# Embedding convolution, sine-feature attention and a top-1 expert feed-forward network

A Trainium2 kernel in raw Bass, and a series of changes to it. Each change is traced through the code, then its result is given.

The kernel takes 128 tiles of 128 tokens in groups of eight and runs convolution, feature, attention and expert stages as a software pipeline with lags 0 to 3, so one iteration works on up to four different groups. Five engine programs run side by side: the tensor engine fills eight PSUM banks, the scalar and vector engines empty them into SBUF, Pool gathers rows, takes inverse roots and sums expert outputs, and the sync queue loads data. Inside the pipeline every use of a bank is a named job; `full` counts fills and `free` counts releases, and `jobs_before` turns a job and an iteration into the count to wait for. Many steps that depend on each other within one engine go through `Chain`, which increments a semaphore and waits on it after each step. The first four iterations and the last few are unrolled, with a hardware loop in between.

## The inputs

The reference program's inputs, by name, type and shape:

~~~text
x: int32 [64, 256]
L0_tok_emb: float32 [50257, 64]
L0_tok_W: float32 [64, 64, 9]
L0_tok_b: float32 [64]
L0_attn_kw1: float32 [64, 64]
L0_attn_kb1: float32 [64]
L0_attn_kw2: float32 [32, 64]
L0_attn_kb2: float32 [32]
L0_attn_qw1: float32 [64, 64]
L0_attn_qb1: float32 [64]
L0_attn_qw2: float32 [32, 64]
L0_attn_qb2: float32 [32]
L0_attn_vw: float32 [64, 64]
L0_attn_vb: float32 [64]
L0_ffn_W1: float32 [64, 256]
L0_ffn_b1: float32 [256]
L0_ffn_Wg: float32 [256, 8]
L0_ffn_bg: float32 [8]
L0_ffn_Wd: float32 [8, 256, 64]
L0_ffn_bd: float32 [8, 64]
~~~

## The kernel

This version passes the check below. Parts that the changes do not touch are left out, as marked.

~~~python
import numpy as np
import concourse.bass as bass
from concourse import mybir
from contextlib import ExitStack
fp32 = mybir.dt.float32
fp32r = mybir.dt.float32r
int32 = mybir.dt.int32
ALU = mybir.AluOpType
ACT = mybir.ActivationFunctionType
AX = mybir.AxisListType.X
P = 128
BATCH, SEQ = 64, 256
D = 64
VOCAB, KSIZE = 50257, 9
REACH = KSIZE // 2
PHASES = 32
HIDDEN, EXPERTS = 256, 8
EPS = 1e-5
TOKENS = BATCH * SEQ
TILES = TOKENS // P
GT = 8
GROUPS = TILES // GT
HALF = GT // 2 * P
WINDOW = KSIZE * D
BLOCKS = (WINDOW + P - 1) // P
EDGE = 2 * REACH
LAST_START = VOCAB - KSIZE
WIN_COLS = WINDOW + 2 * EDGE + 1
TAIL = WIN_COLS - (BLOCKS - 1) * P
PI_BELOW = float(np.nextafter(np.float32(np.pi), np.float32(0)))
LAG_CONV, LAG_FEATURES, LAG_ATTEND, LAG_FFN = 0, 1, 2, 3
ITERATIONS = GROUPS + LAG_FFN
BANK_JOBS = {
# ... lines 34 to 44 left out
BANK_OF = {job: bank for bank, jobs in BANK_JOBS.items() for job, _ in jobs}
def jobs_before(job, i, groups):
    jobs = BANK_JOBS[BANK_OF[job]]
    count, reached = 0, False
    for name, lag in jobs:
        reached = reached or name == job
        if isinstance(i, int):
            count += min(max(i - lag, 0), groups)
            if not reached and 0 <= i - lag < groups:
                count += 1
        else:
            count += -lag + (0 if reached else 1)
    return count if isinstance(i, int) else i * len(jobs) + count
class Chain:
    def __init__(self, engine, sem, group, steps, done=0):
        self.engine, self.sem, self.base, self.steps, self.n = engine, sem, group * steps, steps, done
    def __call__(self, instruction):
        self.n += 1
        instruction.then_inc(self.sem, 1)
        self.engine.wait_ge(self.sem, self.base + self.n)
    def end(self):
        assert self.n == self.steps
def over_last(ap, n):
    return ap.unsqueeze(2).broadcast_to([ap.shape[0], ap.shape[1], n])
def build(nc, x, emb, conv_w, conv_b, kw1, kb1, kw2, kb2, qw1, qb1, qw2, qb2, vw, vb,
# ... lines 70 to 72 left out
    with ExitStack() as ctx:
        def sb(name, shape, dt=fp32):
            return ctx.enter_context(nc.sbuf_tensor(name, shape, dt))
        def sem(name):
            return ctx.enter_context(nc.semaphore(name))
# ... lines 78 to 103 left out
        phase_q_b = sb("phase_q_b", [P, 1])
        v_b = sb("v_b", [P, D])
        up_b = sb("up_b", [P, 2])
        gate_b = sb("gate_b", [P, 1])
        fold = sb("fold", [P, 1])
        sin_scale = sb("sin_scale", [P, 1])
        sin_shift = sb("sin_shift", [P, 1])
        minus_half = sb("minus_half", [P, GT])
        x_rows = sb("x_rows", [P, P], int32)
        x_float = sb("x_float", [P, P])
# ... lines 114 to 133 left out
        feature_q = sb("feature_q", [P, 2, HALF])
        value_hi = sb("value_hi", [P, GT, D])
        value = sb("value", [P, GT, D])
        attn = sb("attn", [P, 2, 2, 3 * P])
        retrieved = sb("retrieved", [P, HALF])
# ... lines 139 to 142 left out
        top = sb("top", [P, GT])
        below = sb("below", [P, GT, EXPERTS])
        ranked = sb("ranked", [P, GT, EXPERTS])
        first = sb("first", [P, GT])
        chosen = sb("chosen", [P, GT, EXPERTS])
        exps = sb("exps", [P, GT, EXPERTS])
        total = sb("total", [P, GT])
        top_prob = sb("top_prob", [P, GT])
        weight = sb("weight", [P, 2 * GT, EXPERTS])
        weight_ch = sb("weight_ch", [GT * EXPERTS, P])
        picked = sb("picked", [P, GT, EXPERTS * D])
        down_raw = picked[:, 0:2, :]
        add4 = sb("add4", [P, 2, 4 * D])
        add2 = sb("add2", [P, 2, 2 * D])
        expert_out = sb("expert_out", [P, GT, D])
        base = sb("base", [P, GT, D])
        result = sb("result", [P, GT, D])
        carrier = sb("carrier", [P, 1])
        carried = sb("carried", [P, 1])
        warm = sb("warm", [P, 1])
        bank = [ctx.enter_context(nc.psum_tensor(f"bank{b}", [P, 512], fp32)) for b in range(8)]
        full = [sem(f"bank{b}_full") for b in range(8)]
        free = [sem(f"bank{b}_free") for b in range(8)]
        s_x = sem("s_x")
        s_conv_w = sem("s_conv_w")
        s_edge_rows = sem("s_edge_rows")
        s_loads = sem("s_loads")
        s_const = sem("s_const")
        s_row_const = sem("s_row_const")
        s_ident = sem("s_ident")
        s_zero = sem("s_zero")
        s_norm = sem("s_norm")
        s_sqrt = sem("s_sqrt")
        s_setup_pe = sem("s_setup_pe")
        s_x_float = sem("s_x_float")
        s_edge_cols = sem("s_edge_cols")
        s_edge_diff = sem("s_edge_diff")
# ... lines 180 to 188 left out
        split_hi = sem("split_hi")
        value_part = sem("value_part")
        wait_carried = sem("wait_carried")
        split_ready = sem("split_ready")
# ... lines 193 to 201 left out
        LN_STEPS, SOFT_STEPS, ADD_STEPS, SETUP_STEPS = 8, 6, 8, 10
        ZEROED, CONSTS_EARLY, CONSTS, LOADS = 6, 7, 9, 38
        block = ctx.enter_context(nc.Block())
        def emit(body):
            def program(eng):
                lead = LAG_FFN + 1
                for i in range(lead):
                    body(eng, i)
                if groups - 1 > lead:
                    with eng.Fori(lead, groups - 1) as i:
                        body(eng, i)
                for i in range(max(groups - 1, lead), iterations):
                    body(eng, i)
            return program
        def runs(i, lag):
            return not isinstance(i, int) or 0 <= i - lag < groups
        def windows_first(i):
            return isinstance(i, int) and i < LAG_FFN
        def wait_full(eng, job, i):
            eng.wait_ge(full[BANK_OF[job]], jobs_before(job, i, groups) + 1)
        def wait_free(eng, job, i):
            n = jobs_before(job, i, groups)
            if not isinstance(n, int) or n > 0:
                eng.wait_ge(free[BANK_OF[job]], n)
        def wait_taken(eng, job, i):
            eng.wait_ge(free[BANK_OF[job]], jobs_before(job, i, groups) + 1)
        def tiles_of(ap, g):
            return ap[:, bass.ds(g * GT, GT), :]
        def by_half(b):
            return bank[b][:, :].rearrange("p (s h d) -> p h s d", h=2, d=D)
        @block.sync
        def _(sp):
            n_rows = tiles
            sp.dma_start(x_rows[0:n_rows, :], x.rearrange("(t p) -> t p", p=P)[0:n_rows, :]).then_inc(s_x, 16)
            k = EDGE + KSIZE
            sp.dma_start(edge_rows[0:EDGE, :], emb[0:1, :].broadcast_to([EDGE, D])).then_inc(s_edge_rows, 16)
            sp.dma_start(edge_rows[EDGE:k, :], emb[0:KSIZE, :]).then_inc(s_edge_rows, 16)
            sp.dma_start(edge_rows[k:k + KSIZE, :], emb[LAST_START:VOCAB, :]).then_inc(s_edge_rows, 16)
            sp.dma_start(edge_rows[k + KSIZE:2 * k, :],
                         emb[VOCAB - 1:VOCAB, :].broadcast_to([EDGE, D])).then_inc(s_edge_rows, 16)
            whole = (BLOCKS - 1) * P
            sp.dma_start(conv_wt[:, 0:BLOCKS - 1, :],
# ... lines 244 to 260 left out
            def column(v):
                return v.rearrange("(p a) -> p a", a=1)
# ... lines 263 to 271 left out
            def store(eng, i):
                if runs(i, LAG_FFN):
                    g = i - LAG_FFN
                    eng.wait_ge(result_ready, g + 1)
                    dst = out.rearrange("(t p) d -> p t d", p=P)[:, bass.ds(g * GT, GT), :]
                    eng.dma_start(dst, result[:, :, :]).then_inc(stored, 16)
# ... lines 278 to 280 left out
        def _(pool):
            G = nc.gpsimd
# ... lines 283 to 295 left out
            G.memset(window[:, :, WIN_COLS - 1:WIN_COLS], 1.0).then_inc(s_const, 1)
            G.memset(minus_half[:, :], -0.5).then_inc(s_const, 1)
            G.memset(weight[:, :, :], 0.0).then_inc(s_const, 1)
            G.memset(feature_q[:, :, :], 0.0).then_inc(s_const, 1)
# ... lines 300 to 325 left out
            def inverse_root(eng, s, g):
                eng.wait_ge(chain_ln[s], g * LN_STEPS + 6)
                G.tensor_tensor(rstd[s][:, :], variance[s][:, :], minus_half[:, :], ALU.pow)\
                    .then_inc(rstd_ready[s], 1)
            def body(eng, i):
# ... lines 331 to 333 left out
                def add_pair(pair, before_last=None):
                    two = slice(2 * pair, 2 * pair + 2)
                    wait_taken(eng, f"expert{2 * pair + 1}", i)
                    chain(G.tensor_tensor(add4[:, :, :], picked[:, two, 0:4 * D], picked[:, two, 4 * D:8 * D],
                                          ALU.add))
                    chain(G.tensor_tensor(add2[:, :, :], add4[:, :, 0:2 * D], add4[:, :, 2 * D:4 * D], ALU.add))
                    last = G.tensor_tensor(expert_out[:, two, :], add2[:, :, 0:D], add2[:, :, D:2 * D], ALU.add)
                    if pair == GT // 2 - 1:
                        last.then_inc(expert_sum, 1)
# ... lines 343 to 346 left out
                if more:
                    gather(eng, i + 1, 1, i)
                if ffn:
                    add_pair(0)
                    add_pair(1)
                if runs(i, LAG_CONV):
                    inverse_root(eng, 1, i)
                if ffn:
                    add_pair(2)
                    add_pair(3)
                    chain.end()
                    eng.wait_ge(expert_sum, g + 1)
                    wait_taken(eng, "down_bias", i)
                    if not isinstance(g, int) or g > 0:
                        eng.wait_ge(stored, 16 * g)
                    G.tensor_tensor(result[:, :, :], expert_out[:, :, :], base[:, :, :], ALU.add)\
                        .then_inc(result_ready, 1)
            emit(body)(pool)
        @block.scalar
        def _(sc):
            S = nc.scalar
# ... lines 368 to 372 left out
            def copy_out(eng, dst, job, i):
                wait_full(eng, job, i)
                S.activation(dst, bank[BANK_OF[job]][:, :], ACT.Copy).then_inc(free[BANK_OF[job]], 1)
            def copy_window(eng, n, i):
                half, k = divmod(n, BLOCKS)
                rows = P if k < BLOCKS - 1 else TAIL
                job = f"window{n}"
                wait_full(eng, job, i)
                S.activation(window_t[0:rows, k, half * HALF:(half + 1) * HALF], bank[BANK_OF[job]][0:rows, :],
                             ACT.Copy).then_inc(free[BANK_OF[job]], 1)
            def body(eng, i):
                conv, features, attend, ffn = (runs(i, lag) for lag in
                                               (LAG_CONV, LAG_FEATURES, LAG_ATTEND, LAG_FFN))
                def halves(ap, half):
                    return ap[:, half * HALF:(half + 1) * HALF]
                def windows(*which):
                    for n in which:
                        if conv:
                            copy_window(eng, n, i)
                def later_windows(*which):
                    if not windows_first(i):
                        windows(*which)
                if isinstance(i, int) and i == LAG_FEATURES:
                    eng.wait_ge(s_loads, 16 * LOADS)
                if windows_first(i):
                    windows(*range(2 * BLOCKS))
                if ffn:
                    g = i - LAG_FFN
                    for half in range(2):
                        copy_out(eng, halves(normed_t[2], half), f"ffn_in{half}", i)
                if ffn:
                    for n in range(4):
                        half, part = divmod(n, 2)
                        job = f"up{n}"
                        if n == 2:
                            later_windows(0, 1)
                        wait_full(eng, job, i)
                        S.activation(act[:, part, half * HALF:(half + 1) * HALF], bank[BANK_OF[job]][:, :],
                                     ACT.Gelu, bias=up_b[:, part:part + 1]).then_inc(free[BANK_OF[job]], 1)
                else:
                    later_windows(0, 1)
                later_windows(2)
                if features:
                    for half in range(2):
                        copy_out(eng, halves(normed_t[1], half), f"attn_in{half}", i)
                if attend:
                    copy_out(eng, retrieved[:, :], "retrieved", i)
                if features:
                    for half in range(2):
                        job = f"hidden{half}"
                        wait_full(eng, job, i)
                        S.activation(halves(hidden, half), bank[BANK_OF[job]][:, :],
                                     ACT.Tanh, bias=hidden_b[:, 0:1]).then_inc(free[BANK_OF[job]], 1)
                later_windows(3)
                if ffn:
                    S.activation(warm[:, :], sin_shift[:, :], ACT.Exp)
                    wait_full(eng, "gate", i)
                    S.activation(logits_ch[:, :], bank[4][:, :], ACT.Identity, bias=gate_b[:, 0:1])\
                        .then_inc(free[4], 1)
                later_windows(4, 5)
                if ffn:
                    eng.wait_ge(chain_soft, g * SOFT_STEPS + 2)
                    S.activation(exps[:, :, :], below[:, :, :], ACT.Exp).then_inc(exps_ready, 1)
                later_windows(6, 7, 8, 9)
                if ffn:
                    wait_full(eng, "weights_ch", i)
                    S.activation(weight_ch[:, :], bank[3][0:GT * EXPERTS, 0:P], ACT.Copy).then_inc(free[3], 1)
                if features:
                    for s, bias in (("k", phase_k_b), ("q", phase_q_b)):
                        job = f"phase_{s}"
                        wait_full(eng, job, i)
                        S.activation(turn[s][:, :], bank[BANK_OF[job]][:, :], ACT.Tanh, bias=bias[:, 0:1])\
                            .then_inc(free[BANK_OF[job]], 1)
                    def sine(dst, s, rows):
                        S.activation(dst, folded[s][rows, :], ACT.Sin, scale=sin_scale[rows, 0:1],
                                     bias=sin_shift[rows, 0:1]).then_inc(feature_ready, 1)
                    g = i - LAG_FEATURES
                    eng.wait_ge(folded_ready, 2 * g + 1)
                    sine(feature_k[:, :], "k", slice(0, P))
                    eng.wait_ge(folded_ready, 2 * g + 2)
                    for half in range(2):
                        rows = slice(half * D, (half + 1) * D)
                        sine(feature_q[rows, half, :], "q", rows)
                S.activation(warm[:, :], sin_shift[:, :], ACT.Gelu)
                if conv:
                    copy_out(eng, conv_ch[:, :], "conv", i)
                    wait_full(eng, "conv_tok", i)
                    S.activation(tiles_of(h_all, i).rearrange("p (h s) d -> p h s d", h=2), by_half(3),
                                 ACT.Copy).then_inc(free[3], 1)
            emit(body)(sc)
        @block.vector
        def _(dve):
            V = nc.vector
            link = Chain(dve, chain_setup, 0, SETUP_STEPS)
            for q in range(4):
                rows = slice(32 * q, 32 * q + 32)
                cosine = q % 2 == 0
                V.memset(fold[rows, :], -1.0 if cosine else 1.0).then_inc(s_row_const, 1)
# ... lines 471 to 478 left out
            link(V.tensor_copy(x_edge[:, 0:tiles], bank[6][:, 0:tiles]))
            link(V.tensor_scalar(x_start_f[:, 0:tiles], x_edge[:, 0:tiles], float(-REACH), 0.0, ALU.add, ALU.max))
            link(V.tensor_scalar(x_start_f[:, 0:tiles], x_start_f[:, 0:tiles], float(LAST_START), None, ALU.min))
            link(V.tensor_copy(x_start[:, 0:tiles], x_start_f[:, 0:tiles]))
            def prepare_starts(g):
                V.tensor_copy(start8[:, :], x_start[:, bass.ds(g * GT, GT)]).then_inc(gather_ready, 1)
            def prepare_edges(g):
                V.tensor_tensor(window[:, :, WINDOW:WINDOW + 2 * EDGE],
                                over_last(x_edge[:, bass.ds(g * GT, GT)], 2 * EDGE),
                                edge_ids[:, :].unsqueeze(1).broadcast_to([P, GT, 2 * EDGE]),
                                ALU.is_equal).then_inc(window_cols, 1)
# ... lines 490 to 508 left out
            def split_feature_weights():
                dve.wait_ge(s_loads, 16 * LOADS)
                link(V.tensor_copy(kq_hi[:, :], kq_raw[:, :]))
                V.tensor_tensor(kq_lo[:, :], kq_raw[:, :], kq_hi[:, :].bitcast(fp32), ALU.subtract)\
                    .then_inc(s_weights_ready, 1)
                link(V.tensor_copy(v_parts[:, 0:D], v_raw[:, 0:D]))
                V.tensor_copy(v_parts[:, 2 * D:4 * D], v_raw[:, D:3 * D]).then_inc(s_weights_ready, 1)
                V.tensor_tensor(v_parts[:, D:2 * D], v_raw[:, 0:D], v_parts[:, 0:D].bitcast(fp32), ALU.subtract)\
                    .then_inc(s_weights_ready, 1)
            def split_ffn_weights():
                link(V.tensor_copy(up_hi[:, :], up_raw[:, :]))
                V.tensor_tensor(up_lo[:, :], up_raw[:, :], up_hi[:, :].bitcast(fp32), ALU.subtract)\
                    .then_inc(s_weights_ready, 1)
                for c in range(2):
                    link(V.tensor_copy(down_hi[:, c, :], down_raw[:, c, :]))
                    V.tensor_tensor(down_lo[:, c, :], down_raw[:, c, :], down_hi[:, c, :].bitcast(fp32),
                                    ALU.subtract).then_inc(s_weights_ready, 1)
                link.end()
            def norm_centre(eng, s, g):
                chain = Chain(eng, chain_ln[s], g, LN_STEPS)
                h = tiles_of(h_all, g)
                chain(V.tensor_reduce(sums[s][:, :], h, axis=AX, op=ALU.add))
                chain(V.tensor_scalar(neg_mean[s][:, :], sums[s][:, :], -1.0 / D, None, ALU.mult))
                chain(V.tensor_tensor(centred[s][:, :, :], h, over_last(neg_mean[s][:, :], D), ALU.add))
                return chain
            def norm_variance(s, chain):
                chain(V.tensor_tensor(squares[:, :, :], centred[s][:, :, :], centred[s][:, :, :], ALU.mult))
                chain(V.tensor_reduce(sums[s][:, :], squares[:, :, :], axis=AX, op=ALU.add))
                chain(V.tensor_scalar(variance[s][:, :], sums[s][:, :], 1.0 / D, EPS, ALU.mult, ALU.add))
            def norm_apply(eng, s, g):
                chain = Chain(eng, chain_ln[s], g, LN_STEPS, done=6)
                eng.wait_ge(rstd_ready[s], g + 1)
                chain(V.tensor_tensor(squares[:, :, :], centred[s][:, :, :], over_last(rstd[s][:, :], D), ALU.mult))
                hi, lo = normed[s][:, :, 0, :], normed[s][:, :, 1, :]
                chain(V.tensor_copy(hi.bitcast(fp32r), squares[:, :, :]))
                V.tensor_tensor(lo, squares[:, :, :], hi, ALU.subtract).then_inc(normed_ready[s], 1)
                chain.end()
            def expert(eng, t, i):
                job = f"expert{t}"
                g = i - LAG_FFN
                if t == 0:
                    eng.wait_ge(weight_ready, g + 1)
                    if not isinstance(g, int) or g > 0:
                        eng.wait_ge(expert_sum, g)
                wait_full(eng, job, i)
                V.tensor_tensor(picked[:, t, :].rearrange("p (e d) -> p e d", e=EXPERTS),
                                bank[BANK_OF[job]][:, :].rearrange("p (e d) -> p e d", e=EXPERTS),
                                over_last(weight[:, t, :], D), ALU.mult).then_inc(free[BANK_OF[job]], 1)
            def body(eng, i):
                conv, features, attend, ffn = (runs(i, lag) for lag in
                                               (LAG_CONV, LAG_FEATURES, LAG_ATTEND, LAG_FFN))
                def picks(*which):
                    for t in which:
                        if ffn:
                            expert(eng, t, i)
                def mask_scores(seq, part):
                    cols, at = (SEQ, 0) if part == "early" else (P, SEQ)
                    job = f"scores{seq}_{part}"
                    b = BANK_OF[job]
                    wait_full(eng, job, i)
                    V.tensor_tensor(attn[:, seq, :, at:at + cols],
                                    bank[b][:, 0:2 * cols].rearrange("p (h c) -> p h c", h=2),
                                    mask[:, at:at + cols].unsqueeze(1).broadcast_to([P, 2, cols]),
                                    ALU.mult).then_inc(free[b], 1)
                def values():
                    if features:
                        for n in range(2):
                            job = f"value{n}"
                            wait_full(eng, job, i)
                            parts = bank[BANK_OF[job]][:, :].rearrange("p (t a d) -> p t a d", t=4, a=2)
                            four = slice(4 * n, 4 * n + 4)
                            V.tensor_tensor(value_hi[:, four, :], parts[:, :, 0, :],
                                            v_b[:, :].unsqueeze(1).broadcast_to([P, 4, D]), ALU.add)\
                                .then_inc(value_part, 1)
                            eng.wait_ge(value_part, 2 * (i - LAG_FEATURES) + n + 1)
                            V.tensor_tensor(value[:, four, :], value_hi[:, four, :], parts[:, :, 1, :], ALU.add)\
                                .then_inc(free[BANK_OF[job]], 1)
                def act_part(ap, n):
                    half, part = divmod(n, 2)
                    return ap[:, part, half * HALF:(half + 1) * HALF]
                def split_high(*which):
                    for n in which:
                        if ffn:
                            wait_taken(eng, f"up{n}", i)
                            V.tensor_copy(act_part(act_hi, n), act_part(act, n)).then_inc(split_hi, 1)
                def split_low(*which):
                    for n in which:
                        if ffn:
                            eng.wait_ge(split_hi, (i - LAG_FFN) * 4 + n + 1)
                            V.tensor_tensor(act_part(act_lo, n), act_part(act, n), act_part(act_hi, n).bitcast(fp32),
                                            ALU.subtract).then_inc(split_ready, 1)
                if attend:
                    mask_scores(0, "early")
                if runs(i + 1, LAG_CONV):
                    eng.wait_ge(gathered[1], 64 * (i + 1))
                    prepare_starts(i + 1)
                if isinstance(i, int) and i == LAG_FEATURES:
                    split_feature_weights()
                if features:
                    norm_apply(eng, 1, i - LAG_FEATURES)
                if isinstance(i, int) and i == LAG_FEATURES:
                    split_ffn_weights()
                if attend:
                    mask_scores(0, "late")
                    mask_scores(1, "early")
                    mask_scores(1, "late")
                split_high(0, 1)
                split_low(0)
                split_high(2)
                split_low(1)
                split_high(3)
                split_low(2)
                if not ffn:
                    values()
                if attend:
                    wait_full(eng, "retrieved_tok", i)
                    h = tiles_of(h_all, i - LAG_ATTEND).rearrange("p (h s) d -> p h s d", h=2)
                    V.tensor_tensor(h, h, by_half(3), ALU.add).then_inc(free[3], 1)
                    wait_taken(eng, "retrieved_tok", i)
                split_low(3)
                if attend:
                    ln = norm_centre(eng, 2, i - LAG_ATTEND)
                if ffn:
                    g = i - LAG_FFN
                    wait_full(eng, "gate_tok", i)
                    chain = Chain(eng, chain_soft, g, SOFT_STEPS)
                    logits = by_half(5)[:, :, :, 0:EXPERTS]
                    chain(V.tensor_reduce(top[:, :].rearrange("p (h s) -> p h s", h=2), logits, axis=AX, op=ALU.max))
                    chain(V.tensor_tensor(
                        below[:, :, :].rearrange("p (h s) e -> p h s e", h=2), logits,
                        top[:, :].rearrange("p (h s) -> p h s", h=2).unsqueeze(3)
                        .broadcast_to([P, 2, 4, EXPERTS]), ALU.subtract))
                    V.scalar_tensor_tensor(ranked[:, :, :], below[:, :, :], 0.0,
                                           priority[:, :].unsqueeze(1).broadcast_to([P, GT, EXPERTS]),
                                           ALU.is_equal, ALU.mult).then_inc(free[5], 1)
                if ffn:
                    wait_taken(eng, "gate_tok", i)
                    chain(V.tensor_reduce(first[:, :], ranked[:, :, :], axis=AX, op=ALU.max))
                    chain(V.tensor_tensor(chosen[:, :, :], ranked[:, :, :], over_last(first[:, :], EXPERTS),
                                          ALU.is_equal))
                if ffn:
                    values()
                if ffn:
                    eng.wait_ge(exps_ready, g + 1)
                    chain(V.tensor_reduce(total[:, :], exps[:, :, :], axis=AX, op=ALU.add))
                    chain(V.reciprocal(top_prob[:, :], total[:, :]))
                    V.tensor_tensor(weight[:, 0:GT, :], chosen[:, :, :], over_last(top_prob[:, :], EXPERTS),
                                    ALU.mult).then_inc(weight_ready, 1)
                    chain.end()
                picks(0)
                if attend:
                    norm_variance(2, ln)
                picks(1, 2)
                if runs(i + 1, LAG_CONV):
                    wait_full(eng, "window9", i)
                    prepare_edges(i + 1)
                if features:
                    for s in "kq":
                        wait_taken(eng, f"phase_{s}", i)
                        V.scalar_tensor_tensor(folded[s][:, :], turn[s][:, :], fold[:, 0:1], turn[s][:, :],
                                               ALU.mult, ALU.max).then_inc(folded_ready, 1)
                if ffn:
                    wait_full(eng, "down_bias", i)
                    if not isinstance(g, int) or g > 0:
                        eng.wait_ge(result_ready, g)
                    V.tensor_tensor(base[:, :, :], tiles_of(h_all, g),
                                    bank[2][:, :].rearrange("p (t d) -> p t d", t=GT), ALU.add)\
                        .then_inc(free[2], 1)
                picks(3, 4)
                if attend:
                    norm_apply(eng, 2, i - LAG_ATTEND)
                picks(5)
                if conv:
                    wait_taken(eng, "conv_tok", i)
                    V.tensor_copy(carried[:, :], minus_half[:, 0:1])
                    ln = norm_centre(eng, 1, i)
                picks(6)
                if conv:
                    norm_variance(1, ln)
                picks(7)
            emit(body)(dve)
        @block.tensor
        def _(pe):
            T = nc.tensor
            pe.wait_ge(s_ident, 2)
            pe.wait_ge(chain_setup, 1)
            T.transpose(bank[6][:, 0:tiles], x_float[0:tiles, :], ident[0:tiles, 0:tiles]).then_inc(s_setup_pe, 1)
            k = 2 * (EDGE + KSIZE)
            pe.wait_ge(s_edge_rows, 64)
            T.transpose(bank[7][0:D, 0:k], edge_rows[:, :], ident[0:k, 0:k]).then_inc(s_edge_cols, 1)
            pe.wait_ge(s_conv_w, 64)
            pe.wait_ge(s_edge_diff, 2 * KSIZE)
            pe.wait_ge(chain_setup, 2)
            for j in range(KSIZE):
                last = T.matmul(bank[6][D:D + 2 * EDGE, 0:D], edge_diff[:, j, :], conv_rows[:, j, :],
                                start=(j == 0), stop=(j == KSIZE - 1))
            last.then_inc(s_setup_pe, 2)
            def token_to_channel(src, job, i):
                half = int(job[-1])
                wait_free(pe, job, i)
                for s in range(4):
                    last = T.transpose(bank[BANK_OF[job]][:, s * P:(s + 1) * P],
                                       src[:, 4 * half + s, :, :].rearrange("p a d -> p (a d)"), ident[:, :])
                last.then_inc(full[BANK_OF[job]], 1)
            def channel_to_token(src, job, i):
                wait_free(pe, job, i)
                for s in range(4):
                    last = T.transpose(bank[BANK_OF[job]][:, s * P:(s + 1) * P], src[:, s * P:(s + 1) * P],
                                       ident[:, :])
                last.then_inc(full[BANK_OF[job]], 1)
            def window_transpose(n, i):
# ... lines 720 to 724 left out
                job = f"window{n}"
                cols = slice(k * P, min((k + 1) * P, WIN_COLS))
                rows = cols.stop - cols.start
                wait_free(pe, job, i)
# ... lines 729 to 732 left out
            def by_halves(job, weights, src, i, k_rows=(P,)):
                b = BANK_OF[job]
                wait_free(pe, job, i)
                for k, rows in enumerate(k_rows):
                    for half in range(2):
                        last = T.matmul(bank[b][half * D:(half + 1) * D, :], weights(k)[0:rows, :],
                                        src(k)[0:rows, half * HALF:(half + 1) * HALF],
                                        start=(k == 0), stop=(k == len(k_rows) - 1))
                last.then_inc(full[b], 1)
            def two_parts(out_ap, hi, lo, src):
                T.matmul(out_ap, hi, src, start=True, stop=False)
                return T.matmul(out_ap, lo, src, start=False, stop=True)
            def expert(t, i):
                job = f"expert{t}"
                b = BANK_OF[job]
                pe.wait_ge(split_ready, (i - LAG_FFN) * 4 + (2 if t < 4 else 4))
                wait_free(pe, job, i)
                cols = slice(t * P, (t + 1) * P)
                products = [(act_hi, down_hi), (act_hi, down_lo), (act_lo, down_hi)]
                for k in range(2):
                    for n, (a, w) in enumerate(products):
                        last = T.matmul(bank[b][:, :], a[:, k, cols], w[:, k, :],
                                        start=(k == 0 and n == 0), stop=(k == 1 and n == 2))
                last.then_inc(full[b], 1)
            def body(eng, i):
                conv, features, attend, ffn = (runs(i, lag) for lag in
                                               (LAG_CONV, LAG_FEATURES, LAG_ATTEND, LAG_FFN))
                def windows(*which):
                    for n in which:
                        if conv:
                            window_transpose(n, i)
                def later_windows(*which):
                    if not windows_first(i):
                        windows(*which)
                def experts(*which):
                    for t in which:
                        if ffn:
                            expert(t, i)
                def scores(seq, part):
                    job = f"scores{seq}_{part}"
                    b = BANK_OF[job]
                    first = seq * SEQ + (P if part == "late" else 0)
                    n = (seq + 1) * SEQ - first
                    wait_free(eng, job, i)
                    T.matmul(bank[b][:, 0:2 * n].rearrange("p (h c) -> p h c", h=2),
                             feature_k[:, first:first + P], feature_q[:, :, first:first + n],
                             start=True, stop=True).then_inc(full[b], 1)
                def retrieve():
                    wait_free(eng, "retrieved", i)
                    for seq in range(2):
                        wait_taken(eng, f"scores{seq}_late", i)
                        for part in range(2):
                            for half in range(2):
                                last = T.matmul(
                                    bank[2][half * D:(half + 1) * D, seq * SEQ + part * P:(seq + 1) * SEQ],
                                    value[:, 4 * half + 2 * seq + part, :],
                                    attn[:, seq, half, (0 if part == 0 else SEQ):SEQ + part * P],
                                    start=(part == 0), stop=(part == 1), skip_group_check=True)
                    last.then_inc(full[2], 1)
                def up(*which):
                    for n in which:
                        if ffn:
                            half, part = divmod(n, 2)
                            job = f"up{n}"
                            wait_taken(eng, f"ffn_in{half}", i)
                            wait_free(eng, job, i)
                            cols = slice(part * P, (part + 1) * P)
                            two_parts(bank[BANK_OF[job]][:, :], up_hi[:, cols], up_lo[:, cols],
                                      normed_t[2][:, half * HALF:(half + 1) * HALF])\
                                .then_inc(full[BANK_OF[job]], 1)
                def values(half):
                    if features:
                        job = f"value{half}"
                        b = BANK_OF[job]
                        wait_free(eng, job, i)
                        for s in range(4):
                            cols = slice((4 * half + s) * P, (4 * half + s + 1) * P)
                            n = 2 * P if s < 3 else P
                            last = T.matmul(bank[b][:, s * P:s * P + n], normed_t[1][:, cols], v_parts[:, 0:n],
                                            start=True, stop=True)
                        last.then_inc(full[b], 1)
                if windows_first(i):
                    windows(*range(2 * BLOCKS))
                if ffn:
                    if isinstance(i, int) and i == LAG_FFN:
                        eng.wait_ge(s_weights_ready, 6)
                    eng.wait_ge(normed_ready[2], i - LAG_FFN + 1)
                    token_to_channel(normed[2], "ffn_in0", i)
                    token_to_channel(normed[2], "ffn_in1", i)
                later_windows(0)
                if attend:
                    eng.wait_ge(feature_ready, 3 * (i - LAG_ATTEND) + 3)
                    scores(0, "early")
                up(0, 1)
                later_windows(1)
                if attend:
                    scores(0, "late")
                up(2, 3)
                if attend:
                    scores(1, "early")
                later_windows(2)
                if features:
                    g = i - LAG_FEATURES
                    if isinstance(g, int) and g == 0:
                        eng.wait_ge(s_weights_ready, 3)
                        eng.wait_ge(s_loads, 16 * LOADS)
                    eng.wait_ge(normed_ready[1], g + 1)
                    token_to_channel(normed[1], "attn_in0", i)
                    token_to_channel(normed[1], "attn_in1", i)
                if attend:
                    scores(1, "late")
                    retrieve()
                if features:
                    for half in range(2):
                        job = f"hidden{half}"
                        wait_taken(eng, f"attn_in{half}", i)
                        wait_free(eng, job, i)
                        two_parts(bank[BANK_OF[job]][:, :], kq_hi[:, :], kq_lo[:, :],
                                  normed_t[1][:, half * HALF:(half + 1) * HALF])\
                            .then_inc(full[BANK_OF[job]], 1)
                later_windows(3)
                if attend:
                    wait_taken(eng, "retrieved", i)
                    channel_to_token(retrieved, "retrieved_tok", i)
                if ffn:
                    wait_taken(eng, "up3", i)
                    by_halves("gate", lambda k: gate_w[:, k, :], lambda k: act[:, k, :], i, (P, P))
                later_windows(4, 5)
                if ffn:
                    wait_taken(eng, "gate", i)
                    channel_to_token(logits_ch, "gate_tok", i)
                values(0)
                later_windows(6, 7)
                values(1)
                experts(0)
                later_windows(8, 9)
                experts(1)
                if ffn:
                    eng.wait_ge(weight_ready, i - LAG_FFN + 1)
                    wait_free(eng, "weights_ch", i)
                    T.transpose(bank[3][:, 0:P], weight[:, :, :].rearrange("p t e -> p (t e)"),
                                ident[:, :]).then_inc(full[3], 1)
                experts(2)
                if features:
                    wait_taken(eng, "hidden1", i)
                    by_halves("phase_k", lambda k: phase_k_w[:, :], lambda k: hidden[:, :], i)
                    by_halves("phase_q", lambda k: phase_q_w[:, :], lambda k: hidden[:, :], i)
                if ffn:
                    wait_taken(eng, "weights_ch", i)
                    wait_free(eng, "down_bias", i)
# ... lines 883 to 899 left out
def kernel(**inputs):
# ... lines 901 to 904 left out
    def t(name):
        return _np.ascontiguousarray(_np.transpose(_np.asarray(inputs[name])))
    def plain(name):
        return _np.ascontiguousarray(_np.asarray(inputs[name]))
# ... lines 909 to 921 left out
    args = [nc.dram_tensor(f"in_{n}", a.shape, _mybir.dt.from_np(a.dtype), kind="ExternalInput").ap()
            for n, a in arrays.items()]
    out = nc.dram_tensor("out_h", (TOKENS, D), _mybir.dt.float32, kind="ExternalOutput").ap()
# ... lines 925 to 928 left out
~~~

## The check

Each version is built for the chip and then run in the instruction-level simulator with its race detector on. The run must end, and the outputs must be finite and agree with the reference within bounds. A version can fail by a data race (a PSUM bank conflict among them), a semaphore race, a deadlock, NaN or inf, wrong values, a read of memory that it has not written, or a refusal by the build. The simulator fills memory that was never written with NaN and refuses most reads of bytes that still belong to an earlier tile.

## Change 1, to the kernel above

~~~diff
--- before.py
+++ after.py
@@ -680,10 +680,9 @@
                 picks(5)
                 if conv:
                     wait_taken(eng, "conv_tok", i)
-                    V.tensor_copy(carried[:, :], minus_half[:, 0:1])
-                    ln = norm_centre(eng, 1, i)
                 picks(6)
                 if conv:
+                    ln = norm_centre(eng, 1, i)
                     norm_variance(1, ln)
                 picks(7)
             emit(body)(dve)
~~~

The change removes the `tensor_copy` into `carried` from the vector body and moves `norm_centre(eng, 1, i)` from before `picks(6)` to after it. Two things are to be checked: whether the `wait_taken` on `conv_tok` still orders the scalar write of `h_all` before `norm_centre` reads it, and whether `picks(6)` can finish without waiting on anything that depends on `chain_ln[1]`.

`wait_taken(eng, "conv_tok", i)` waits until `free[3]` reaches `jobs_before` plus one. The increment for that job is attached to the scalar copy into `tiles_of(h_all, i)`, so it fires when that write is complete. The wait still stands in front of `picks(6)`. The Trainium skill's PSUM page calls the VectorE queue strict FIFO, so the reduction and the addition in `norm_centre`, now issued after `picks(6)`, remain behind the wait. No printed line reads `carried`, and its copy raised no semaphore.

`expert(eng, 6, i)` waits only for `wait_full` of `expert6`; the `expert_sum` wait belongs to `t == 0`. `norm_centre` supplies counts 1 to 3 of the eight on `chain_ln[1]`. The printed waiter outside the vector engine is `inverse_root`, which needs `g * LN_STEPS + 6`. Counts 4 to 6 come from `norm_variance(1, ln)`, which already stood behind `picks(6)`. The tensor engine's `expert` waits for `split_ready` and a bank count. So `picks(6)` ends, the count reaches 6, and Pool proceeds to `add_pair(2)`.

Verdict: it passes the check.

Result: the version passed the check.

## Change 2, on top of change 1

This one passes the check and is taken as given; later changes start from it.

~~~diff
--- before.py
+++ after.py
@@ -158,7 +158,6 @@
         base = sb("base", [P, GT, D])
         result = sb("result", [P, GT, D])
         carrier = sb("carrier", [P, 1])
-        carried = sb("carried", [P, 1])
         warm = sb("warm", [P, 1])
         bank = [ctx.enter_context(nc.psum_tensor(f"bank{b}", [P, 512], fp32)) for b in range(8)]
         full = [sem(f"bank{b}_full") for b in range(8)]
@@ -411,10 +410,10 @@
                                      ACT.Gelu, bias=up_b[:, part:part + 1]).then_inc(free[BANK_OF[job]], 1)
                 else:
                     later_windows(0, 1)
-                later_windows(2)
                 if features:
                     for half in range(2):
                         copy_out(eng, halves(normed_t[1], half), f"attn_in{half}", i)
+                later_windows(2)
                 if attend:
                     copy_out(eng, retrieved[:, :], "retrieved", i)
                 if features:
@@ -570,19 +569,6 @@
                                     bank[b][:, 0:2 * cols].rearrange("p (h c) -> p h c", h=2),
                                     mask[:, at:at + cols].unsqueeze(1).broadcast_to([P, 2, cols]),
                                     ALU.mult).then_inc(free[b], 1)
-                def values():
-                    if features:
-                        for n in range(2):
-                            job = f"value{n}"
-                            wait_full(eng, job, i)
-                            parts = bank[BANK_OF[job]][:, :].rearrange("p (t a d) -> p t a d", t=4, a=2)
-                            four = slice(4 * n, 4 * n + 4)
-                            V.tensor_tensor(value_hi[:, four, :], parts[:, :, 0, :],
-                                            v_b[:, :].unsqueeze(1).broadcast_to([P, 4, D]), ALU.add)\
-                                .then_inc(value_part, 1)
-                            eng.wait_ge(value_part, 2 * (i - LAG_FEATURES) + n + 1)
-                            V.tensor_tensor(value[:, four, :], value_hi[:, four, :], parts[:, :, 1, :], ALU.add)\
-                                .then_inc(free[BANK_OF[job]], 1)
                 def act_part(ap, n):
                     half, part = divmod(n, 2)
                     return ap[:, part, half * HALF:(half + 1) * HALF]
@@ -618,8 +604,6 @@
                 split_low(1)
                 split_high(3)
                 split_low(2)
-                if not ffn:
-                    values()
                 if attend:
                     wait_full(eng, "retrieved_tok", i)
                     h = tiles_of(h_all, i - LAG_ATTEND).rearrange("p (h s) d -> p h s d", h=2)
@@ -646,8 +630,18 @@
                     chain(V.tensor_reduce(first[:, :], ranked[:, :, :], axis=AX, op=ALU.max))
                     chain(V.tensor_tensor(chosen[:, :, :], ranked[:, :, :], over_last(first[:, :], EXPERTS),
                                           ALU.is_equal))
-                if ffn:
-                    values()
+                if features:
+                    for n in range(2):
+                        job = f"value{n}"
+                        wait_full(eng, job, i)
+                        parts = bank[BANK_OF[job]][:, :].rearrange("p (t a d) -> p t a d", t=4, a=2)
+                        four = slice(4 * n, 4 * n + 4)
+                        V.tensor_tensor(value_hi[:, four, :], parts[:, :, 0, :],
+                                        v_b[:, :].unsqueeze(1).broadcast_to([P, 4, D]), ALU.add)\
+                            .then_inc(value_part, 1)
+                        eng.wait_ge(value_part, 2 * (i - LAG_FEATURES) + n + 1)
+                        V.tensor_tensor(value[:, four, :], value_hi[:, four, :], parts[:, :, 1, :], ALU.add)\
+                            .then_inc(free[BANK_OF[job]], 1)
                 if ffn:
                     eng.wait_ge(exps_ready, g + 1)
                     chain(V.tensor_reduce(total[:, :], exps[:, :, :], axis=AX, op=ALU.add))
@@ -824,12 +818,10 @@
                     scores(0, "early")
                 up(0, 1)
                 later_windows(1)
+                up(2, 3)
                 if attend:
                     scores(0, "late")
-                up(2, 3)
-                if attend:
                     scores(1, "early")
-                later_windows(2)
                 if features:
                     g = i - LAG_FEATURES
                     if isinstance(g, int) and g == 0:
@@ -840,6 +832,8 @@
                     token_to_channel(normed[1], "attn_in1", i)
                 if attend:
                     scores(1, "late")
+                later_windows(2)
+                if attend:
                     retrieve()
                 if features:
                     for half in range(2):
~~~

## Change 3, on top of change 2

~~~diff
--- before.py
+++ after.py
@@ -569,6 +569,19 @@
                                     bank[b][:, 0:2 * cols].rearrange("p (h c) -> p h c", h=2),
                                     mask[:, at:at + cols].unsqueeze(1).broadcast_to([P, 2, cols]),
                                     ALU.mult).then_inc(free[b], 1)
+                def values():
+                    if features:
+                        for n in range(2):
+                            job = f"value{n}"
+                            wait_full(eng, job, i)
+                            parts = bank[BANK_OF[job]][:, :].rearrange("p (t a d) -> p t a d", t=4, a=2)
+                            four = slice(4 * n, 4 * n + 4)
+                            V.tensor_tensor(value_hi[:, four, :], parts[:, :, 0, :],
+                                            v_b[:, :].unsqueeze(1).broadcast_to([P, 4, D]), ALU.add)\
+                                .then_inc(value_part, 1)
+                            eng.wait_ge(value_part, 2 * (i - LAG_FEATURES) + n + 1)
+                            V.tensor_tensor(value[:, four, :], value_hi[:, four, :], parts[:, :, 1, :], ALU.add)\
+                                .then_inc(free[BANK_OF[job]], 1)
                 def act_part(ap, n):
                     half, part = divmod(n, 2)
                     return ap[:, part, half * HALF:(half + 1) * HALF]
@@ -818,10 +831,12 @@
                     scores(0, "early")
                 up(0, 1)
                 later_windows(1)
+                if attend:
+                    scores(0, "late")
                 up(2, 3)
                 if attend:
-                    scores(0, "late")
                     scores(1, "early")
+                later_windows(2)
                 if features:
                     g = i - LAG_FEATURES
                     if isinstance(g, int) and g == 0:
~~~

The change defines `values()` again in the vector body, puts `scores(0, "late")` back before `up(2, 3)`, and adds `later_windows(2)` after `scores(1, "early")` in the tensor body. Two things are to be checked: whether `full` of the `window2` bank rises exactly once per `window2` job, and whether each value job is added and released exactly once per iteration.

`later_windows(2)` now stands twice in the tensor body, after `scores(1, "early")` and after `scores(1, "late")`. `windows_first(i)` covers iterations 0 to 2, so from iteration 3 `window_transpose(2, i)` runs twice, while the scalar body copies `window2` once, behind its `attn_in` copies. `jobs_before` returns the same n for both calls, so one counted job gets two fills.

In iteration 3 the first fill goes in once `free` has reached n. The tensor engine then transposes `attn_in0` and `attn_in1`, issues `scores(1, "late")`, and repeats `wait_free` for n, which is already met. It writes the bank again. The scalar engine's `wait_full` asks for n + 1, which the first fill supplied, so its read needs nothing from the second. No line orders that read against the second fill, and both touch one bank on all 128 partitions. The skill's PSUM page says the hardware does not arbitrate such a pair.

`values()` is only defined; no printed line calls it. The inline loop under `if features` adds and releases each value job once, so that place holds.

Verdict: it fails with a data race.

Result: the version failed with a data race.

~~~text
PsumBankConflict: PSUM bank conflict (core 0): Activation READ(bank0) and the earlier PE WRITE(bank0) both use PSUM bank 0, partitions 0-31, and nothing orders them: the earlier instruction is PE instruction #281 and engine Activation is only synchronized with PE instructions through #276. Two engines may not access one 2048-byte PSUM bank within the same 32-partition quadrant at the same time, reads included and whether or not their bytes overlap (here partitions 0-127 on PE and 0-127 on Activation): the bank is one single-ported RAM per partition and the hardware does not arbitrate. On trn2 the NEFF runs to completion and NRT reports TRAINIUM_NC_ERROR_TYPE_PSUM_COLLISION (NRT_EXEC_COMPLETED_WITH_ERR, code 1004), a colliding read can return corrupted data and a colliding Activation or DVE write is mostly dropped; measured for every pairing of a PE write, an Activation read or write and a DVE read or write in one block, clean across quadrants and across banks. Order the two with a semaphore wait, or put them on different banks. (neuron-cc's scheduler fences such pairs, in a pass concourse does not run; Tile serializes the accesses to each PSUM bank.)
[cut]
~~~

## Change 4, on top of change 2

~~~diff
--- before.py
+++ after.py
@@ -410,10 +410,10 @@
                                      ACT.Gelu, bias=up_b[:, part:part + 1]).then_inc(free[BANK_OF[job]], 1)
                 else:
                     later_windows(0, 1)
+                later_windows(2)
                 if features:
                     for half in range(2):
                         copy_out(eng, halves(normed_t[1], half), f"attn_in{half}", i)
-                later_windows(2)
                 if attend:
                     copy_out(eng, retrieved[:, :], "retrieved", i)
                 if features:
@@ -569,6 +569,19 @@
                                     bank[b][:, 0:2 * cols].rearrange("p (h c) -> p h c", h=2),
                                     mask[:, at:at + cols].unsqueeze(1).broadcast_to([P, 2, cols]),
                                     ALU.mult).then_inc(free[b], 1)
+                def values():
+                    if features:
+                        for n in range(2):
+                            job = f"value{n}"
+                            wait_full(eng, job, i)
+                            parts = bank[BANK_OF[job]][:, :].rearrange("p (t a d) -> p t a d", t=4, a=2)
+                            four = slice(4 * n, 4 * n + 4)
+                            V.tensor_tensor(value_hi[:, four, :], parts[:, :, 0, :],
+                                            v_b[:, :].unsqueeze(1).broadcast_to([P, 4, D]), ALU.add)\
+                                .then_inc(value_part, 1)
+                            eng.wait_ge(value_part, 2 * (i - LAG_FEATURES) + n + 1)
+                            V.tensor_tensor(value[:, four, :], value_hi[:, four, :], parts[:, :, 1, :], ALU.add)\
+                                .then_inc(free[BANK_OF[job]], 1)
                 def act_part(ap, n):
                     half, part = divmod(n, 2)
                     return ap[:, part, half * HALF:(half + 1) * HALF]
@@ -818,10 +831,12 @@
                     scores(0, "early")
                 up(0, 1)
                 later_windows(1)
+                if attend:
+                    scores(0, "late")
                 up(2, 3)
                 if attend:
-                    scores(0, "late")
                     scores(1, "early")
+                later_windows(2)
                 if features:
                     g = i - LAG_FEATURES
                     if isinstance(g, int) and g == 0:
@@ -832,8 +847,6 @@
                     token_to_channel(normed[1], "attn_in1", i)
                 if attend:
                     scores(1, "late")
-                later_windows(2)
-                if attend:
                     retrieve()
                 if features:
                     for half in range(2):
~~~

The change returns `later_windows(2)` to its earlier place in the scalar and tensor bodies, puts `scores(0, "late")` back before `up(2, 3)`, and defines `values()` again in the vector body. Two things are to be checked: whether `window2` is written once and copied once per iteration in the order of `BANK_JOBS`, and whether each value job increments `free` exactly once.

The tensor body calls `later_windows(2)` once, between `scores(1, "early")` and the `attn_in` transposes; the call in front of `retrieve()` is gone. The scalar body calls it once, ahead of the `attn_in` copies. In iterations 0 to 2 `later_windows` does nothing, and `windows(*range(2 * BLOCKS))` covers `window2`. That is one fill and one copy per iteration. Both bodies now list their jobs line for line as the printed kernel does, and that kernel meets the counts `jobs_before` takes from `BANK_JOBS`.

`values()` has a definition and no call. The inline loop under `if features` runs once per feature group: one `free` per job, and two counts of `value_part` against waits for `2 * (i - LAG_FEATURES) + n + 1`.

In iteration 1 `attend` is false, so no `retrieved_tok` wait precedes the loop. In iteration 2 one does, but the tensor engine issues `retrieved_tok` before `values(0)`. From iteration 3 `gate_tok` also comes before `values(0)`. Neither wait needs this iteration's value releases, so no circle forms.

Verdict: it passes the check.

Result: the version passed the check.
